# A change to a kernel

A Trainium2 kernel in raw Bass. Each change is traced through the code before it is run; then its result is given, and at the end why.

## The inputs

From the reference program:

~~~python
kernel_name = 'mk_macaron_d1_jaxref_r8_90f061'
~~~

The reference program's inputs, by name, type and shape:

~~~text
L0_attn_x: float32 [8, 1024, 128]
L0_attn_W_in: float32 [128, 772]
L0_attn_conv_w: float32 [512, 4]
L0_attn_conv_b: float32 [512]
L0_attn_dt_bias: float32 [4]
L0_attn_A_log: float32 [4]
L0_attn_D: float32 [4]
L0_attn_norm_w: float32 [256]
L0_attn_W_out: float32 [256, 128]
L0_ffn_router_w: float32 [8, 128]
L0_ffn_w_gate: float32 [8, 128, 256]
L0_ffn_w_up: float32 [8, 128, 256]
L0_ffn_w_down: float32 [8, 256, 128]
~~~

## The kernel

This version passes the check below. Parts that the changes do not touch are left out, as marked.

~~~python
import concourse.bass as bass
from concourse import mybir
from contextlib import ExitStack
P = 128
D = 128
BATCH, SEQ = 8, 1024
N = BATCH * SEQ
TILES = N // P
E = 8
H = 256
XB = 4
T = 512
HALF = TILES // 2
SLOTS = N // T + E - 1
REGION = N // 2 + T
WROW = 2 * H + 2 * D
LN_EPS = 1e-5
INNER = 2 * D
HEADS, HD = 4, 64
STATE = 128
# ... lines 21 to 23 left out
ZW = INNER + HEADS
CT = SEQ // P
# ... lines 26 to 32 left out
AX = mybir.AxisListType
ds = bass.ds
class Chain:
    def __init__(self, eng, sem, base=0):
        self.eng, self.sem, self.base, self.n = eng, sem, base, 0
    def __call__(self, ins):
        ins.then_inc(self.sem, 1)
        self.n += 1
        self.eng.wait_ge(self.sem, self.base + self.n)
def bc(ap, shape):
    return ap.broadcast_to(shape)
def build(nc, io, out):
    ctx = ExitStack()
    with ctx:
        def sb(name, shape, dt=fp32):
            return ctx.enter_context(nc.sbuf_tensor(name, shape, dt))
        def sem(name):
            return ctx.enter_context(nc.semaphore(name))
        banks = [ctx.enter_context(nc.psum_tensor(f"bank{i}", [P, 512], fp32)) for i in range(8)]
        x_sb = sb("x_sb", [P, TILES, D])
        xn_sb = sb("xn_sb", [P, TILES, D])
        ident = sb("ident", [P, P])
        before_bf = sb("before_bf", [P, P], bf16)
        ones_bf = sb("ones_bf", [P, P], bf16)
        upto = sb("upto", [P, P])
        after = sb("after", [P, P])
        ones = sb("ones", [P, P])
        rank8 = sb("rank8", [P, E])
        earlier8 = sb("earlier8", [P, E, E])
        thresh = sb("thresh", [P, N // 2 // T])
        region = sb("region", [P, E])
        region_step = sb("region_step", [P, E])
        zeros = sb("zeros", [P, T // P * D])
        slot_no = sb("slot_no", [P, SLOTS])
        rw_sb = sb("rw_sb", [D, E])
# ... lines 68 to 75 left out
        xd_dram = [nc.dram_tensor(f"x_dispatched{h}", (E * REGION, D), fp32, kind="Internal").ap() for h in range(2)]
# ... lines 77 to 150 left out
            def dve(self, dve, e):
                dve.wait_ge(self.s_raw[e % 2], 48 * (e // 2 + 1))
                if e >= 2:
                    dve.wait_ge(self.s_wst[e % 2], 16 * (e // 2))
                w = self.w_two[e % 2]
                nc.vector.tensor_copy(w[:, 0:WROW], self.w_raw[:, e % 2, :]).then_inc(self.s_high, 1)
                dve.wait_ge(self.s_high, e + 1)
                nc.vector.tensor_tensor(w[:, WROW:], self.w_raw[:, e % 2, :], w[:, 0:WROW].bitcast(fp32),
                                        ALU.subtract).then_inc(self.s_split, 1)
# ... lines 160 to 182 left out
        gate = sb("gate", [P, 2, TILES])
        slots_used = sb("slots_used", [P, 2], i32)
        slot_at = sb("slot_at", [P, 2, 2, SLOTS], i32)
        row = [sb("row1", [P, TILES], i32), sb("row2", [P, TILES], i32)]
        row_y = [sb("row_y1", [P, TILES], i32), sb("row_y2", [P, TILES], i32)]
        def rsqrt(c, r, v, tmp):
            c(nc.vector.tensor_scalar(r.bitcast(i32), v.bitcast(i32), -0.5, float(0x5F3759DF), ALU.mult, ALU.add))
            for _ in range(3):
                c(nc.vector.tensor_tensor(tmp, r, r, ALU.mult))
                c(nc.vector.scalar_tensor_tensor(out=tmp, in0=tmp, scalar=-0.5, in1=v, op0=ALU.mult, op1=ALU.mult))
                c(nc.vector.scalar_tensor_tensor(out=r, in0=tmp, scalar=1.5, in1=r, op0=ALU.add, op1=ALU.mult))
        def scatter(t, sent):
            for k in range(2):
                nc.gpsimd.indirect_dma_start(out=xd_dram[t // HALF], in_=xn_sb[:, t, :], in_offset=None,
                                             out_offset=bass.IndirectOffsetOnAxis(ap=row[k][:, t:t + 1], axis=0)
                                             ).then_inc(sent, 16)
# ... lines 199 to 203 left out
        class Combine:
# ... lines 205 to 210 left out
            def wait_done(self, eng, tiles):
                eng.wait_ge(self.s_both, tiles + self.shift)
# ... lines 213 to 217 left out
            def dve(self, dve, t):
                n = t + self.shift
                dve.wait_ge(self.s_back[n % 4], 32 * (n // 4 + 1))
                y = self.y_in[n % 4]
                nc.vector.scalar_tensor_tensor(out=x_sb[:, t, :], in0=y[0][:], scalar=gate[:, 0, t:t + 1],
                                               in1=x_sb[:, t, :], op0=ALU.mult, op1=ALU.add).then_inc(self.s_one, 1)
# ... lines 224 to 245 stand in the diff
            gsum = tb("gsum", [P, TILES])
            work = tb("work", [P, G, E])
            work2 = tb("work2", [P, G])
            selb = [tb(f"selb{i}", [P, G, E], bf16) for i in range(2)]
            carry = [tb(f"carry{i}", [P, E], bf16) for i in range(2)]
            tsum = tb("tsum", [P, E])
# ... lines 252 to 263 left out
            big = tb("big", [P, HALF, E])
            big2 = tb("big2", [P, HALF])
            s_ms = sem(f"{tag}_moments")
            s_xn = sem(f"{tag}_normed")
            s_tr = sem(f"{tag}_transposed")
            s_xT = sem(f"{tag}_xT_in_sbuf")
# ... lines 270 to 275 stand in the diff
            s_total = sem(f"{tag}_totals")
            s_tread = sem(f"{tag}_totals_read")
# ... lines 278 to 391 stand in the diff
                    c(nc.vector.reciprocal(gsum[:], gsum[:]))
# ... lines 393 to 516 stand in the diff
        def experts_in(tag, besides, tb):
            w_slot = [tb(f"w_slot{i}", [P, 2 * WROW], f32r) for i in range(3)]
            xr = [tb(f"xr{i}", [P, 4, D]) for i in range(XB)]
            xh = [tb(f"xh{i}", [D, T], f32r) for i in range(2)]
            xl = [tb(f"xl{i}", [D, T], f32r) for i in range(2)]
            sg = [tb(f"sg{i}", [P, T]) for i in range(2)]
# ... lines 523 to 565 left out
            with nc.Block() as block:
# ... lines 567 to 610 left out
                def _(pool):
                    for t in range(HALF, TILES):
                        scatter(t, s_sent)
                    pool.wait_ge(s_sent, 16 * 2 * HALF)
                    for s in range(2):
                        pool.wait_ge(s_yo[s], 16 * ((SLOTS + 1 - s) // 2))
                    for t in range(HALF):
                        combine.pool(pool, t)
# ... lines 619 to 729 left out
                def _(dve):
# ... lines 731 to 757 left out
                    for t in range(TOTAL):
# ... lines 759 to 764 left out
                        if 0 <= t - COMBINE < HALF // 2:
                            for n in range(2):
                                combine.dve(dve, 2 * (t - COMBINE) + n)
# ... lines 768 to 777 stand in the diff
            dt = [tb(f"dt{s}", [P, CT, HEADS]) for s in range(2)]
# ... lines 779 to 847 left out
            B = BATCH
# ... lines 849 to 854 stand in the diff
                def _(pool):
                    nc.gpsimd.memset(xTb[0][:, 0:4].bitcast(fp32), 0.0).then_inc(s_zz, 1)
                    nc.gpsimd.memset(xTb[1][:, 0:4].bitcast(fp32), 0.0).then_inc(s_zz, 1)
                    def mask(t):
# ... lines 859 to 862 left out
                        nc.gpsimd.tensor_tensor(dam[t % 2][:], bc(da[b % 2][:, c, :].unsqueeze(2), [P, HEADS, P]),
                                                bc(upto[:].unsqueeze(1), [P, HEADS, P]), ALU.mult).then_inc(s_dm, 1)
                    def skip(t):
# ... lines 866 to 868 left out
                        nc.gpsimd.tensor_tensor(xsd[t % 2][:], tok[t % 2][:, 0:INNER].rearrange("p (h d) -> p h d", d=HD),
                                                bc(d_skip[:].unsqueeze(2), [P, HEADS, HD]), ALU.mult).then_inc(s_xd, 1)
                    mask(0)
                    skip(0)
                    for t in range(TILES):
                        if t + 1 < TILES:
                            mask(t + 1)
# ... lines 876 to 881 stand in the diff
                        for h in range(2):
                            pe.wait_ge(s_xn, 2 * b + h + 1)
                            if b or h:
                                pe.wait_ge(s_ce, 8 * b)
                            for j in range(4):
                                last = pe.transpose(b_acc[h][:, j * P:(j + 1) * P], xn_sb[:, CT * b + 4 * h + j, :], ident[:])
                            last.then_inc(s_tr, 1)
# ... lines 889 to 903 left out
                    def zdt(b, c):
# ... lines 905 to 908 left out
                        for i, (x, w) in enumerate(((0, 0), (0, 1), (1, 0))):
                            last = pe.matmul(b_z[:, 0:ZW], xTb[x][:, at:at + P], wz[w][:], start=(i == 0), stop=(i == 2))
                        last.then_inc(s_z, 1)
                        used[0] += 1
                    used = [0, 0]
                    def z_bank_free(pe):
                        if used[0]:
# ... lines 916 to 921 stand in the diff
                        cs = cT[b % 2]
# ... lines 923 to 925 left out
                        for j, k in enumerate((0, 1, 2)):
                            pe.transpose(b_tok[:, j * P:(j + 1) * P], cs[k][:, cols], ident[:])
                        pe.wait_ge(s_da, b + 1)
                        at = INNER + STATE
# ... lines 930 to 938 stand in the diff
                    def mid(t):
# ... lines 940 to 979 left out
                    for t in range(TILES):
# ... lines 981 to 996 left out
                            project(t - 1)
# ... lines 998 to 1003 stand in the diff
                def _(act):
                    def x_high(b):
                        for h in range(2):
                            act.wait_ge(s_tr, 2 * b + h + 1)
# ... lines 1008 to 1010 left out
                            nc.scalar.activation(xTb[0][:, 4 + 512 * h:516 + 512 * h], b_acc[h][:], ACT.Copy).then_inc(s_xh, 1)
                    def norm(b, h):
                        act.wait_ge(s_lv, b + 1)
                        for t in range(CT * b + 4 * h, CT * b + 4 * h + 4):
                            last = nc.scalar.activation(xn_sb[:, t, :], x_sb[:, t, :], ACT.Identity,
                                                        bias=shb[:, t % CT:t % CT + 1], scale=rsb[:, t % CT:t % CT + 1])
                        last.then_inc(s_xn, 1)
# ... lines 1018 to 1085 left out
                    for t in range(TILES):
# ... lines 1087 to 1098 left out
                                conv_copy(b + ahead, g)
                        if t >= 1:
# ... lines 1101 to 1106 stand in the diff
                            norm(b + 2, 0)
                            norm(b + 2, 1)
                        if more and c == 5:
                            silus(b + 1)
                    y_copy(TILES - 1)
                    out_copy(TILES - 1)
# ... lines 1113 to 1118 stand in the diff
                            combine.dve(dve, t)
                            combine.wait_done(dve, t + 1)
                        ch(nc.vector.bn_stats(st[:, c, :], x_sb[:, t, :]))
                    def normalise(b):
                        for c in range(CT):
                            last = nc.vector.bn_aggr(mvb[:, c, :], st[:, c, :])
                        ch(last)
                        ch(nc.vector.tensor_scalar(var[:], mvb[:, :, 1], LN_EPS, None, ALU.add))
                        if b:
                            dve.wait_ge(s_xn, 2 * b)
# ... lines 1129 to 1237 left out
                    for t in range(TILES):
# ... lines 1239 to 1251 left out
                            finish_rows(b - 1)
                        if b + 2 < B and c == 3:
# ... lines 1254 to 1261 stand in the diff
            with nc.Block() as block:
                @block.gpsimd
                def _(pool):
                    for t in range(HALF, TILES):
                        combine.pool(pool, t)
                @block.vector
                def _(dve):
                    for t in range(HALF, TILES):
                        combine.dve(dve, t)
                @block.sync
                def _(sp):
                    for b in range(BATCH):
                        combine.wait_done(sp, CT * (b + 1))
                        sp.dma_start(out[b * SEQ:(b + 1) * SEQ, :].rearrange("(t p) d -> p t d", p=P),
                                     x_sb[:, CT * b:CT * b + CT, :]).then_inc(s_out, 16)
# ... lines 1277 to 1287 stand in the diff
def kernel(**inputs):
    import numpy as np
# ... lines 1290 to 1292 left out
    given["x"] = given["x"].reshape(N, D)
# ... lines 1294 to 1307 left out
~~~

## The check

Each version is built for the chip and then run in the instruction-level simulator with its race detector on. The run must end, and the outputs must be finite and agree with the reference within bounds. A version can fail by a data race, a semaphore race, a deadlock, NaN or inf, wrong values, a read of memory that it has not written, or a refusal by the build. The simulator fills memory that was never written with NaN and refuses most reads of bytes that still belong to an earlier tile.

## Change 1, to the kernel above

~~~diff
--- before.py
+++ after.py
@@ -224,22 +224,17 @@
                 dve.wait_ge(self.s_one, n + 1)
                 nc.vector.scalar_tensor_tensor(out=x_sb[:, t, :], in0=y[1][:], scalar=gate[:, 1, t:t + 1],
                                                in1=x_sb[:, t, :], op0=ALU.mult, op1=ALU.add).then_inc(self.s_both, 1)
-        def route(tag):
-            with ExitStack() as tmp:
-                tb = lambda name, shape, dt=fp32: tmp.enter_context(nc.sbuf_tensor(f"{tag}_{name}", shape, dt))
-                route_in(tag, tb, Setup(tb) if tag == "r1" else None)
-        def route_in(tag, tb, setup):
-            G = 16
-            XG = G // 4
-            Q = TILES // G
-            QH = Q // 2
+        G = 16
+        XG = G // 4
+        Q = TILES // G
+        QH = Q // 2
+        def router(tag, tb):
             stats = tb("stats", [P, 2, G, 6])
             mv = tb("mv", [P, 2, G, 2])
             var = tb("var", [P, G])
             rstd = tb("rstd", [P, 2, G])
             shift = tb("shift", [P, 2, G])
             ntmp = tb("newton", [P, G])
-            xT = [tb(f"xT{i}", [D, G * P]) for i in range(2)]
             logit = tb("logit", [P, G, E])
             sel = tb("sel", [P, 2, TILES, E])
             best = tb("best", [P, 2, TILES])
@@ -270,6 +265,8 @@
             s_lg = sem(f"{tag}_logits_made")
             s_ch = sem(f"{tag}_chain")
             s_gt = sem(f"{tag}_sigmoid")
+            s_lread = sem(f"{tag}_logits_read")
+            s_cread = sem(f"{tag}_counts_read")
             s_selb = sem(f"{tag}_selected")
             s_cnt = sem(f"{tag}_counted")
             s_row = sem(f"{tag}_rows_known")
@@ -278,114 +275,161 @@
             s_pad = sem(f"{tag}_pads_known")
             s_pw = sem(f"{tag}_pads_written")
             s_sent = sem(f"{tag}_rows_sent")
-            b_x, b_l, b_p = banks[0:4], banks[4:6], banks[6:8]
-            with nc.Block() as block:
-                @block.vector
-                def _(dve):
-                    c = Chain(dve, s_ch)
-                    def moments(q):
-                        i = q % 2
-                        if q >= 2:
-                            dve.wait_ge(s_xn, XG * (q - 1))
-                        if setup:
-                            dve.wait_ge(setup.s_x[q], 32)
-                        for j in range(G):
-                            last = nc.vector.bn_stats(stats[:, i, j, :], x_sb[:, G * q + j, :])
-                        c(last)
-                        for j in range(G):
-                            last = nc.vector.bn_aggr(mv[:, i, j, :], stats[:, i, j, :])
-                        c(last)
-                        c(nc.vector.tensor_scalar(var[:], mv[:, i, :, 1], LN_EPS, None, ALU.add))
-                        rsqrt(c, rstd[:, i, :], var[:], ntmp[:])
-                        nc.vector.scalar_tensor_tensor(out=shift[:, i, :], in0=mv[:, i, :, 0], scalar=-1.0,
-                                                       in1=rstd[:, i, :], op0=ALU.mult, op1=ALU.mult).then_inc(s_ms, 1)
-                    def choose(q):
-                        i = q % 2
-                        tiles = slice(G * q, G * q + G)
-                        full = [P, G, E]
-                        dve.wait_ge(s_lg, q + 1)
-                        c(nc.vector.tensor_copy(logit[:], b_l[i][:, 0:G * E].rearrange("p (j e) -> p j e", e=E)))
-                        for k in range(2):
-                            c(nc.vector.tensor_reduce(best[:, k, tiles], logit[:], AX.X, ALU.max))
-                            c(nc.vector.tensor_tensor(work[:], logit[:], bc(best[:, k, tiles].unsqueeze(2), full), ALU.is_equal))
-                            c(nc.vector.tensor_tensor(work[:], work[:], bc(rank8[:].unsqueeze(1), full), ALU.mult))
-                            c(nc.vector.tensor_reduce(work2[:], work[:], AX.X, ALU.max))
-                            c(nc.vector.tensor_tensor(sel[:, k, tiles, :], work[:], bc(work2[:].unsqueeze(2), full), ALU.is_equal))
-                            if k == 0:
-                                c(nc.vector.scalar_tensor_tensor(out=logit[:], in0=sel[:, 0, tiles, :], scalar=-3e38,
-                                                                 in1=logit[:], op0=ALU.mult, op1=ALU.add))
-                        nc.vector.tensor_tensor(selb[i][:], sel[:, 0, tiles, :], sel[:, 1, tiles, :], ALU.add
-                                                ).then_inc(s_selb, 1)
-                        dve.wait_ge(s_selb, q + 1)
-                        c(nc.vector.tensor_reduce(tsum[:], selb[i][:].rearrange("p t e -> p e t"), AX.X, ALU.add))
-                        if q >= 1:
-                            dve.wait_ge(s_cnt, q)
-                        if q % QH:
-                            c(nc.vector.tensor_tensor(carry[(q + 1) % 2][:], carry[i][:], tsum[:], ALU.add))
-                        else:
-                            c(nc.vector.tensor_copy(carry[(q + 1) % 2][:], tsum[:]))
-                    def place(q):
-                        tiles = slice(G * q, G * q + G)
-                        dve.wait_ge(s_cnt, q + 1)
-                        c(nc.vector.tensor_tensor(at[:], b_p[q % 2][:, 0:G * E].rearrange("p (j e) -> p j e", e=E),
-                                                  bc(region[:].unsqueeze(1), [P, G, E]), ALU.add))
-                        for k in range(2):
-                            c(nc.vector.tensor_tensor(work[:], at[:], sel[:, k, tiles, :], ALU.mult))
-                            c(nc.vector.tensor_reduce(work2[:], work[:], AX.X, ALU.add))
-                            c(nc.vector.tensor_copy(row[k][:, tiles], work2[:]))
-                        nc.vector.tensor_copy(work2[:, 0:1], row[0][:, G * q:G * q + 1]).then_inc(s_row, 1)
-                    def slots(h):
-                        dve.wait_ge(s_total, h + 1)
-                        nc.vector.tensor_copy(count[:], b_p[0][:, G * E:G * E + E]).then_inc(s_tread, 1)
-                        dve.wait_ge(s_tread, h + 1)
-                        c(nc.vector.tensor_tensor(step[:], count[:], region[:], ALU.add))
-                        nc.vector.tensor_copy(pad_at[:, h, :], step[:]).then_inc(s_pad, 1)
-                        ns = [P, E, N // 2 // T]
-                        c(nc.vector.tensor_tensor(cmp8t[:], bc(count[:].unsqueeze(2), ns), bc(thresh[:].unsqueeze(1), ns), ALU.is_gt))
-                        c(nc.vector.tensor_reduce(need[:], cmp8t[:], AX.X, ALU.add))
-                        c(nc.vector.tensor_reduce(total[:], need[:], AX.X, ALU.add))
-                        c(nc.vector.tensor_copy(slots_used[:, h:h + 1], total[:]))
-                        c(nc.vector.tensor_tensor(cmp8[:], bc(need[:].unsqueeze(1), [P, E, E]), earlier8[:], ALU.mult))
-                        c(nc.vector.tensor_reduce(first[:], cmp8[:], AX.X, ALU.add))
-                        c(nc.vector.scalar_tensor_tensor(out=offset[:], in0=first[:], scalar=-float(T), in1=region[:],
-                                                         op0=ALU.mult, op1=ALU.add))
-                        c(nc.vector.tensor_copy(step[:], region_step[:]))
-                        c(nc.vector.scalar_tensor_tensor(out=step[:, 1:], in0=need[:, 0:E - 1], scalar=-float(T),
-                                                         in1=region_step[:, 1:], op0=ALU.mult, op1=ALU.add))
-                        ns = [P, SLOTS, E]
-                        c(nc.vector.tensor_tensor(cmpslot[:], bc(slot_no[:].unsqueeze(2), ns), bc(first[:].unsqueeze(1), ns), ALU.is_ge))
-                        c(nc.vector.tensor_reduce(slotf[:, 0, :], cmpslot[:], AX.X, ALU.add))
-                        c(nc.vector.tensor_scalar(slotf[:, 0, :], slotf[:, 0, :], -1.0, float(P), ALU.add, ALU.mult))
-                        c(nc.vector.tensor_tensor(cmpslot[:], cmpslot[:], bc(step[:].unsqueeze(1), ns), ALU.mult))
-                        c(nc.vector.tensor_reduce(slotf[:, 1, :], cmpslot[:], AX.X, ALU.add))
-                        c(nc.vector.scalar_tensor_tensor(out=slotf[:, 1, :], in0=slot_no[:], scalar=float(T), in1=slotf[:, 1, :],
-                                                         op0=ALU.mult, op1=ALU.add))
-                        c(nc.vector.scalar_tensor_tensor(out=slotf[:, 1, :], in0=slot_no[:], scalar=total[:, 0:1],
-                                                         in1=slotf[:, 1, :], op0=ALU.is_lt, op1=ALU.mult))
-                        c(nc.vector.tensor_copy(slot_at[:, h, :, :], slotf[:]))
-                        full = [P, HALF, E]
-                        tiles = slice(HALF * h, HALF * h + HALF)
-                        for k in range(2):
-                            c(nc.vector.tensor_tensor(big[:], sel[:, k, tiles, :], bc(offset[:].unsqueeze(1), full), ALU.mult))
-                            c(nc.vector.tensor_reduce(big2[:], big[:], AX.X, ALU.add))
-                            c(nc.vector.tensor_tensor(row_y[k][:, tiles], row[k][:, tiles], big2[:], ALU.subtract))
-                    moments(0)
-                    moments(1)
-                    if setup:
-                        dve.wait_ge(setup.s_const, 1)
-                    for q in range(Q):
-                        choose(q)
-                        if q == 0:
-                            place(q)
-                        if q + 2 < Q:
-                            moments(q + 2)
-                        if q > 0:
-                            place(q)
-                        if setup:
-                            for e in range(E // Q * q, E // Q * (q + 1)):
-                                setup.dve(dve, e)
-                        if q % QH == QH - 1:
-                            slots(q // QH)
+            class Router:
+                signals = dict(chain=s_ch, logits_read=s_lread, counts_read=s_cread, turned_read=s_xT, rows=s_row,
+                               chosen=s_selb, sigmoid=s_gt, pads=s_pad, pads_written=s_pw, sent=s_sent, total_read=s_tread)
+                chained = 0
+                xT = None
+                @staticmethod
+                def stats(dve, c, q, tiles):
+                    if q >= 2:
+                        dve.wait_ge(s_xn, XG * (q - 1))
+                    for j in tiles:
+                        last = nc.vector.bn_stats(stats[:, q % 2, j, :], x_sb[:, G * q + j, :])
+                    c(last)
+                @staticmethod
+                def moments(dve, c, q):
+                    i = q % 2
+                    for j in range(G):
+                        last = nc.vector.bn_aggr(mv[:, i, j, :], stats[:, i, j, :])
+                    c(last)
+                    c(nc.vector.tensor_scalar(var[:], mv[:, i, :, 1], LN_EPS, None, ALU.add))
+                    rsqrt(c, rstd[:, i, :], var[:], ntmp[:])
+                    nc.vector.scalar_tensor_tensor(out=shift[:, i, :], in0=mv[:, i, :, 0], scalar=-1.0,
+                                                   in1=rstd[:, i, :], op0=ALU.mult, op1=ALU.mult).then_inc(s_ms, 1)
+                @staticmethod
+                def choose(dve, c, q, bank):
+                    i = q % 2
+                    tiles = slice(G * q, G * q + G)
+                    full = [P, G, E]
+                    dve.wait_ge(s_lg, q + 1)
+                    nc.vector.tensor_copy(logit[:], bank[:, 0:G * E].rearrange("p (j e) -> p j e", e=E)).then_inc(s_lread, 1)
+                    dve.wait_ge(s_lread, q + 1)
+                    for k in range(2):
+                        c(nc.vector.tensor_reduce(best[:, k, tiles], logit[:], AX.X, ALU.max))
+                        c(nc.vector.tensor_tensor(work[:], logit[:], bc(best[:, k, tiles].unsqueeze(2), full), ALU.is_equal))
+                        c(nc.vector.tensor_tensor(work[:], work[:], bc(rank8[:].unsqueeze(1), full), ALU.mult))
+                        c(nc.vector.tensor_reduce(work2[:], work[:], AX.X, ALU.max))
+                        c(nc.vector.tensor_tensor(sel[:, k, tiles, :], work[:], bc(work2[:].unsqueeze(2), full), ALU.is_equal))
+                        if k == 0:
+                            c(nc.vector.scalar_tensor_tensor(out=logit[:], in0=sel[:, 0, tiles, :], scalar=-3e38,
+                                                             in1=logit[:], op0=ALU.mult, op1=ALU.add))
+                    nc.vector.tensor_tensor(selb[i][:], sel[:, 0, tiles, :], sel[:, 1, tiles, :], ALU.add
+                                            ).then_inc(s_selb, 1)
+                    dve.wait_ge(s_selb, q + 1)
+                    c(nc.vector.tensor_reduce(tsum[:], selb[i][:].rearrange("p t e -> p e t"), AX.X, ALU.add))
+                    if q >= 1:
+                        dve.wait_ge(s_cnt, q)
+                    if q % QH:
+                        c(nc.vector.tensor_tensor(carry[(q + 1) % 2][:], carry[i][:], tsum[:], ALU.add))
+                    else:
+                        c(nc.vector.tensor_copy(carry[(q + 1) % 2][:], tsum[:]))
+                @staticmethod
+                def place(dve, c, q, bank):
+                    tiles = slice(G * q, G * q + G)
+                    dve.wait_ge(s_cnt, q + 1)
+                    nc.vector.tensor_tensor(at[:], bank[:, 0:G * E].rearrange("p (j e) -> p j e", e=E),
+                                              bc(region[:].unsqueeze(1), [P, G, E]), ALU.add).then_inc(s_cread, 1)
+                    dve.wait_ge(s_cread, q + 1)
+                    for k in range(2):
+                        c(nc.vector.tensor_tensor(work[:], at[:], sel[:, k, tiles, :], ALU.mult))
+                        c(nc.vector.tensor_reduce(work2[:], work[:], AX.X, ALU.add))
+                        c(nc.vector.tensor_copy(row[k][:, tiles], work2[:]))
+                    nc.vector.tensor_copy(work2[:, 0:1], row[0][:, G * q:G * q + 1]).then_inc(s_row, 1)
+                @staticmethod
+                def slots(dve, c, h, bank):
+                    dve.wait_ge(s_total, h + 1)
+                    nc.vector.tensor_copy(count[:], bank[:, G * E:G * E + E]).then_inc(s_tread, 1)
+                    dve.wait_ge(s_tread, h + 1)
+                    c(nc.vector.tensor_tensor(step[:], count[:], region[:], ALU.add))
+                    nc.vector.tensor_copy(pad_at[:, h, :], step[:]).then_inc(s_pad, 1)
+                    ns = [P, E, N // 2 // T]
+                    c(nc.vector.tensor_tensor(cmp8t[:], bc(count[:].unsqueeze(2), ns), bc(thresh[:].unsqueeze(1), ns), ALU.is_gt))
+                    c(nc.vector.tensor_reduce(need[:], cmp8t[:], AX.X, ALU.add))
+                    c(nc.vector.tensor_reduce(total[:], need[:], AX.X, ALU.add))
+                    c(nc.vector.tensor_copy(slots_used[:, h:h + 1], total[:]))
+                    c(nc.vector.tensor_tensor(cmp8[:], bc(need[:].unsqueeze(1), [P, E, E]), earlier8[:], ALU.mult))
+                    c(nc.vector.tensor_reduce(first[:], cmp8[:], AX.X, ALU.add))
+                    c(nc.vector.scalar_tensor_tensor(out=offset[:], in0=first[:], scalar=-float(T), in1=region[:],
+                                                     op0=ALU.mult, op1=ALU.add))
+                    c(nc.vector.tensor_copy(step[:], region_step[:]))
+                    c(nc.vector.scalar_tensor_tensor(out=step[:, 1:], in0=need[:, 0:E - 1], scalar=-float(T),
+                                                     in1=region_step[:, 1:], op0=ALU.mult, op1=ALU.add))
+                    ns = [P, SLOTS, E]
+                    c(nc.vector.tensor_tensor(cmpslot[:], bc(slot_no[:].unsqueeze(2), ns), bc(first[:].unsqueeze(1), ns), ALU.is_ge))
+                    c(nc.vector.tensor_reduce(slotf[:, 0, :], cmpslot[:], AX.X, ALU.add))
+                    c(nc.vector.tensor_scalar(slotf[:, 0, :], slotf[:, 0, :], -1.0, float(P), ALU.add, ALU.mult))
+                    c(nc.vector.tensor_tensor(cmpslot[:], cmpslot[:], bc(step[:].unsqueeze(1), ns), ALU.mult))
+                    c(nc.vector.tensor_reduce(slotf[:, 1, :], cmpslot[:], AX.X, ALU.add))
+                    c(nc.vector.scalar_tensor_tensor(out=slotf[:, 1, :], in0=slot_no[:], scalar=float(T), in1=slotf[:, 1, :],
+                                                     op0=ALU.mult, op1=ALU.add))
+                    c(nc.vector.scalar_tensor_tensor(out=slotf[:, 1, :], in0=slot_no[:], scalar=total[:, 0:1],
+                                                     in1=slotf[:, 1, :], op0=ALU.is_lt, op1=ALU.mult))
+                    c(nc.vector.tensor_copy(slot_at[:, h, :, :], slotf[:]))
+                    full = [P, HALF, E]
+                    tiles = slice(HALF * h, HALF * h + HALF)
+                    for k in range(2):
+                        c(nc.vector.tensor_tensor(big[:], sel[:, k, tiles, :], bc(offset[:].unsqueeze(1), full), ALU.mult))
+                        c(nc.vector.tensor_reduce(big2[:], big[:], AX.X, ALU.add))
+                        c(nc.vector.tensor_tensor(row_y[k][:, tiles], row[k][:, tiles], big2[:], ALU.subtract))
+                @staticmethod
+                def norm(act, q, h):
+                    i = q % 2
+                    act.wait_ge(s_ms, q + 1)
+                    for j in range(4 * h, 4 * h + 4):
+                        last = nc.scalar.activation(xn_sb[:, G * q + j, :], x_sb[:, G * q + j, :], ACT.Identity,
+                                                    bias=shift[:, i, j:j + 1], scale=rstd[:, i, j:j + 1])
+                    last.then_inc(s_xn, 1)
+                @staticmethod
+                def xT_copy(act, q, h, bank):
+                    xT = Router.xT
+                    if q >= len(xT):
+                        act.wait_ge(s_lg, q - len(xT) + 1)
+                    act.wait_ge(s_tr, XG * q + h + 1)
+                    nc.scalar.activation(xT[q % len(xT)][:, 512 * h:512 * h + 512], bank[:], ACT.Copy).then_inc(s_xT, 1)
+                @staticmethod
+                def turn(pe, q, h, bank):
+                    pe.wait_ge(s_xn, XG * q + h + 1)
+                    if q >= 1:
+                        pe.wait_ge(s_xT, XG * (q - 1) + h + 1)
+                    for j in range(4):
+                        last = pe.transpose(bank[:, j * P:(j + 1) * P], xn_sb[:, G * q + 4 * h + j, :], ident[:])
+                    last.then_inc(s_tr, 1)
+                @staticmethod
+                def logits(pe, q, bank):
+                    xT = Router.xT
+                    if q >= 2:
+                        pe.wait_ge(s_lread, q - 1)
+                    for j in range(G):
+                        if j % 4 == 0:
+                            pe.wait_ge(s_xT, XG * q + j // 4 + 1)
+                        last = pe.matmul(bank[:, j * E:(j + 1) * E], xT[q % len(xT)][:, j * P:(j + 1) * P], rw_sb[:],
+                                         start=True, stop=True)
+                    last.then_inc(s_lg, 1)
+                @staticmethod
+                def counts(pe, q, bank):
+                    pe.wait_ge(s_selb, q + 1)
+                    if q >= 2:
+                        pe.wait_ge(s_cread, q - 1)
+                    if q == QH:
+                        pe.wait_ge(s_tread, 1)
+                    s = selb[q % 2]
+                    out3 = bank[:, 0:G * E]
+                    pe.matmul(out3, before_bf[:], s[:].rearrange("p t e -> p (t e)"), start=True, stop=False)
+                    if q % QH:
+                        pe.matmul(out3.rearrange("p (t e) -> p t e", e=E), ones_bf[:],
+                                  bc(carry[q % 2][:].unsqueeze(1), [P, G, E]), start=False, stop=False)
+                    for j in range(G - 1):
+                        last = pe.matmul(bank[:, (j + 1) * E:G * E].rearrange("p (t e) -> p t e", e=E), ones_bf[:],
+                                         bc(s[:, j:j + 1, :], [P, G - 1 - j, E]), start=False, stop=(j == G - 2))
+                    last.then_inc(s_cnt, 1)
+                @staticmethod
+                def total(pe, h, bank):
+                    pe.wait_ge(s_row, QH * (h + 1))
+                    pe.matmul(bank[:, G * E:G * E + E], ones_bf[:], carry[QH * (h + 1) % 2][:], start=True,
+                              stop=True).then_inc(s_total, 1)
+                @staticmethod
+                def gates(dve, c):
                     dve.wait_ge(s_gt, 1)
                     c(nc.vector.tensor_tensor(gsum[:], gate[:, 0, :], gate[:, 1, :], ALU.add))
                     c(nc.vector.tensor_scalar(gsum[:], gsum[:], 1e-10, None, ALU.add))
@@ -393,124 +437,125 @@
                     for k in range(2):
                         c(nc.vector.scalar_tensor_tensor(out=gate[:, k, :], in0=gate[:, k, :], scalar=0.5, in1=gsum[:],
                                                          op0=ALU.mult, op1=ALU.mult))
+                @staticmethod
+                def sigmoid(act):
+                    act.wait_ge(s_selb, Q)
+                    nc.scalar.activation(gate[:], best[:], ACT.Sigmoid).then_inc(s_gt, 1)
+                @staticmethod
+                def scatter(pool, t):
+                    if t % G == 0:
+                        pool.wait_ge(s_row, t // G + 1)
+                    scatter(t, s_sent)
+                @staticmethod
+                def pads(sp, h):
+                    sp.wait_ge(s_pad, h + 1)
+                    for e in range(E):
+                        at_e = sp.value_load(pad_at[0:1, h, e:e + 1], min_val=0, max_val=E * REGION - T)
+                        sp.dma_start(xd_dram[h][ds(at_e, T), :].rearrange("(p j) d -> p (j d)", p=P),
+                                     zeros[:]).then_inc(s_pw, 16)
+            return Router
+        def route(r, tb, setup, start=0, sent=0):
+            b_x, b_l, b_p = banks[0:4], banks[4:6], banks[6:8]
+            r.xT = [tb(f"xT{i}", [D, G * P]) for i in range(2)]
+            with nc.Block() as block:
+                @block.vector
+                def _(dve):
+                    c = Chain(dve, r.signals["chain"], r.chained)
+                    for q in (start, start + 1):
+                        if setup:
+                            dve.wait_ge(setup.s_x[q], 32)
+                        r.stats(dve, c, q, range(G))
+                        r.moments(dve, c, q)
+                    if setup:
+                        dve.wait_ge(setup.s_const, 1)
+                    if start == QH:
+                        r.slots(dve, c, 0, b_p[0])
+                    for q in range(start, Q):
+                        r.choose(dve, c, q, b_l[q % 2])
+                        if q == start:
+                            r.place(dve, c, q, b_p[q % 2])
+                        if q + 2 < Q:
+                            if setup:
+                                dve.wait_ge(setup.s_x[q + 2], 32)
+                            r.stats(dve, c, q + 2, range(G))
+                            r.moments(dve, c, q + 2)
+                        if q > start:
+                            r.place(dve, c, q, b_p[q % 2])
+                        if setup:
+                            for e in range(E // Q * q, E // Q * (q + 1)):
+                                setup.dve(dve, e)
+                        if q % QH == QH - 1:
+                            r.slots(dve, c, q // QH, b_p[0])
+                    r.gates(dve, c)
                 @block.scalar
                 def _(act):
-                    def norm(q, quarters=range(XG)):
-                        i = q % 2
-                        act.wait_ge(s_ms, q + 1)
-                        for h in quarters:
-                            for j in range(4 * h, 4 * h + 4):
-                                last = nc.scalar.activation(xn_sb[:, G * q + j, :], x_sb[:, G * q + j, :], ACT.Identity,
-                                                            bias=shift[:, i, j:j + 1], scale=rstd[:, i, j:j + 1])
-                            last.then_inc(s_xn, 1)
-                    def xT_copy(q, quarters=range(XG)):
-                        if q >= 2:
-                            act.wait_ge(s_lg, q - 1)
-                        for h in quarters:
-                            act.wait_ge(s_tr, XG * q + h + 1)
-                            nc.scalar.activation(xT[q % 2][:, 512 * h:512 * h + 512], b_x[h][:], ACT.Copy
-                                                 ).then_inc(s_xT, 1)
                     if setup:
                         act.wait_ge(setup.s_x[0], 32)
                     for h in range(XG):
-                        norm(0, [h])
+                        r.norm(act, start, h)
                         if h >= 1:
-                            xT_copy(0, [h - 1])
-                    xT_copy(0, [XG - 1])
+                            r.xT_copy(act, start, h - 1, b_x[h - 1])
+                    r.xT_copy(act, start, XG - 1, b_x[XG - 1])
                     if setup:
                         act.wait_ge(setup.s_x[1], 32)
-                    norm(1)
-                    for q in range(Q):
+                    for h in range(XG):
+                        r.norm(act, start + 1, h)
+                    for q in range(start, Q):
                         if q + 1 < Q:
-                            xT_copy(q + 1)
+                            for h in range(XG):
+                                r.xT_copy(act, q + 1, h, b_x[h])
                         if q + 2 < Q:
                             if setup:
                                 act.wait_ge(setup.s_x[q + 2], 32)
-                            norm(q + 2)
+                            for h in range(XG):
+                                r.norm(act, q + 2, h)
                         if setup and q >= 1:
                             for e in range(E // Q * (q - 1), E // Q * q):
                                 setup.act(act, e)
                     if setup:
                         for e in range(E // Q * (Q - 1), E):
                             setup.act(act, e)
-                    act.wait_ge(s_selb, Q)
-                    nc.scalar.activation(gate[:], best[:], ACT.Sigmoid).then_inc(s_gt, 1)
+                    r.sigmoid(act)
                     if setup:
                         setup.act_end(act)
                 @block.tensor
                 def _(pe):
                     def turn(q):
                         for h in range(XG):
-                            pe.wait_ge(s_xn, XG * q + h + 1)
-                            if q >= 1:
-                                pe.wait_ge(s_xT, XG * (q - 1) + h + 1)
-                            for j in range(4):
-                                last = pe.transpose(b_x[h][:, j * P:(j + 1) * P], xn_sb[:, G * q + 4 * h + j, :], ident[:])
-                            last.then_inc(s_tr, 1)
-                    def logits(q):
-                        if q >= 2:
-                            pe.wait_ge(s_selb, q - 1)
-                        for j in range(G):
-                            if j % 4 == 0:
-                                pe.wait_ge(s_xT, XG * q + j // 4 + 1)
-                            last = pe.matmul(b_l[q % 2][:, j * E:(j + 1) * E], xT[q % 2][:, j * P:(j + 1) * P], rw_sb[:],
-                                             start=True, stop=True)
-                        last.then_inc(s_lg, 1)
-                    def counts(q):
-                        pe.wait_ge(s_selb, q + 1)
-                        if q >= 2:
-                            pe.wait_ge(s_row, q - 1)
-                        if q == QH:
-                            pe.wait_ge(s_tread, 1)
-                        s = selb[q % 2]
-                        out3 = b_p[q % 2][:, 0:G * E]
-                        pe.matmul(out3, before_bf[:], s[:].rearrange("p t e -> p (t e)"), start=True, stop=False)
-                        if q % QH:
-                            pe.matmul(out3.rearrange("p (t e) -> p t e", e=E), ones_bf[:],
-                                      bc(carry[q % 2][:].unsqueeze(1), [P, G, E]), start=False, stop=False)
-                        for j in range(G - 1):
-                            last = pe.matmul(b_p[q % 2][:, (j + 1) * E:G * E].rearrange("p (t e) -> p t e", e=E), ones_bf[:],
-                                             bc(s[:, j:j + 1, :], [P, G - 1 - j, E]), start=False, stop=(j == G - 2))
-                        last.then_inc(s_cnt, 1)
+                            r.turn(pe, q, h, b_x[h])
                     if setup:
                         pe.wait_ge(setup.s_const, 1)
                         pe.wait_ge(setup.s_rw, 16)
-                    turn(0)
-                    logits(0)
-                    turn(1)
-                    for q in range(Q):
-                        if q == 0:
-                            counts(0)
+                    if start == QH:
+                        r.total(pe, 0, b_p[0])
+                    turn(start)
+                    r.logits(pe, start, b_l[start % 2])
+                    turn(start + 1)
+                    for q in range(start, Q):
+                        if q == start:
+                            r.counts(pe, q, b_p[q % 2])
                         if q + 1 < Q:
-                            logits(q + 1)
-                        if q > 0:
-                            counts(q)
+                            r.logits(pe, q + 1, b_l[(q + 1) % 2])
+                        if q > start:
+                            r.counts(pe, q, b_p[q % 2])
                         if q % QH == QH - 1:
-                            pe.wait_ge(s_row, q + 1)
-                            pe.matmul(b_p[0][:, G * E:G * E + E], ones_bf[:], carry[(q + 1) % 2][:], start=True,
-                                      stop=True).then_inc(s_total, 1)
+                            r.total(pe, q // QH, b_p[0])
                         if q + 2 < Q:
                             turn(q + 2)
                 @block.gpsimd
                 def _(pool):
                     if setup:
                         setup.pool(pool)
-                    for t in range(HALF):
-                        if t % G == 0:
-                            pool.wait_ge(s_row, t // G + 1)
-                        scatter(t, s_sent)
-                    pool.wait_ge(s_sent, 16 * 2 * HALF)
+                    for t in range(sent, HALF):
+                        r.scatter(pool, t)
+                    pool.wait_ge(r.signals["sent"], 16 * 2 * HALF)
                 @block.sync
                 def _(sp):
                     if setup:
                         setup.sp(sp)
                     for h in range(2):
-                        sp.wait_ge(s_pad, h + 1)
-                        for e in range(E):
-                            at_e = sp.value_load(pad_at[0:1, h, e:e + 1], min_val=0, max_val=E * REGION - T)
-                            sp.dma_start(xd_dram[h][ds(at_e, T), :].rearrange("(p j) d -> p (j d)", p=P),
-                                         zeros[:]).then_inc(s_pw, 16)
-                    sp.wait_ge(s_pw, 16 * 2 * E)
+                        r.pads(sp, h)
+                    sp.wait_ge(r.signals["pads_written"], 16 * 2 * E)
         def experts(tag, besides):
             with ExitStack() as tmp:
                 experts_in(tag, besides, lambda name, shape, dt=fp32: tmp.enter_context(nc.sbuf_tensor(f"{tag}_{name}", shape, dt)))
@@ -768,10 +813,11 @@
                     combine.wait_done(dve, HALF)
                     if besides:
                         besides.dve_end(dve)
-        def mixer(tmp):
+        def mixer(tmp, r):
             def tb(name, shape, dt=fp32):
                 return tmp.enter_context(nc.sbuf_tensor(name, shape, dt))
             combine = Combine(tb, 0)
+            r.xT = [tb("xT_routed", [D, G * P])]
             xTb = [tb("xT_high", [D, 4 + SEQ], f32r), tb("xT_low", [D, 4 + SEQ], f32r)]
             cT = [[tb(f"cT{s}{k}", [P, SEQ]) for k in range(CH)] for s in range(2)]
             zr = [tb(f"z{s}", [P, CT, ZW]) for s in range(2)]
@@ -849,6 +895,9 @@
             groups = [(k, h) for h in range(2) for k in range(CH)]
             CONVS = [[(1, 3)], [(1, 4)], [(1, 5)], [(1, 6)], [(1, 7)], [], [(2, 0), (2, 1)], [(2, 2)]]
             ZSTEPS = CT // 2
+            STATS, MOMENTS, NORM, TURN, LOGITS, COUNTS, SCATTER = (4, 6), 7, 8, 9, 14, 16, 17
+            def since(t, q, stage):
+                return t - (G * (q + 1) + stage)
             AHEAD = 2 * CT + 4
             with nc.Block() as block:
                 @block.gpsimd
@@ -876,6 +925,11 @@
                             skip(t + 1)
                         if HALF <= t + AHEAD + 2 < TILES:
                             combine.pool(pool, t + AHEAD + 2)
+                        if 0 <= since(t, 0, SCATTER) < G:
+                            r.scatter(pool, since(t, 0, SCATTER))
+                        if since(t, 1, SCATTER) >= 0:
+                            for n in range(2):
+                                r.scatter(pool, G + 2 * since(t, 1, SCATTER) + n)
                 @block.tensor
                 def _(pe):
                     def turn(b):
@@ -916,6 +970,10 @@
                             pe.wait_ge(s_zc, used[0])
                         if used[1]:
                             pe.wait_ge(s_q2, used[1])
+                    g_read = [None]
+                    def g_bank_free(pe):
+                        if g_read[0]:
+                            pe.wait_ge(*g_read[0])
                     def front(t):
                         b, c = divmod(t, CT)
                         cols = slice(c * P, (c + 1) * P)
@@ -930,9 +988,9 @@
                         pe.matmul(b_tok[:, at:at + HEADS], upto[:], da[b % 2][:, c, :], start=True, stop=True)
                         pe.matmul(b_tok[:, at + HEADS:at + 2 * HEADS], ones[:], da[b % 2][:, c, :], start=True,
                                   stop=True).then_inc(s_tk, 1)
-                        if t >= 1:
-                            pe.wait_ge(s_gm, t)
+                        g_bank_free(pe)
                         pe.matmul(b_g[:, 0:P], cs[2][:, cols], cs[3][:, cols], start=True, stop=True).then_inc(s_g, 1)
+                        g_read[0] = (s_gm, t + 1)
                         pe.wait_ge(s_dm, t + 1)
                         pe.matmul(b_seg[:], after[:], dam[t % 2][:].rearrange("p h i -> p (h i)"), start=True,
                                   stop=True).then_inc(s_sg, 1)
@@ -998,6 +1056,20 @@
                         mid(t)
                         if more and c < ZSTEPS:
                             zdt(b + 1, 2 * c + 1)
+                        for q in range(QH):
+                            h = since(t, q, TURN)
+                            if 0 <= h < XG:
+                                g_bank_free(pe)
+                                r.turn(pe, q, h, b_g)
+                                g_read[0] = (r.signals["turned_read"], XG * q + h + 1)
+                            if since(t, q, LOGITS) == 0:
+                                g_bank_free(pe)
+                                r.logits(pe, q, b_g)
+                                g_read[0] = (r.signals["logits_read"], q + 1)
+                            if since(t, q, COUNTS) == 0:
+                                g_bank_free(pe)
+                                r.counts(pe, q, b_g)
+                                g_read[0] = (r.signals["counts_read"], q + 1)
                     turn_y(TILES - 1)
                     project(TILES - 1)
                 @block.scalar
@@ -1101,6 +1173,11 @@
                             out_copy(t - 1)
                         if more and c < ZSTEPS:
                             z_copy(b + 1, 2 * c + 1)
+                        for q in range(QH):
+                            if 0 <= since(t, q, TURN) < XG:
+                                r.xT_copy(act, q, since(t, q, TURN), b_g)
+                            if 0 <= since(t, q, NORM) < XG:
+                                r.norm(act, q, since(t, q, NORM))
                         if more and c == 4:
                             dt_exp(b + 1)
                         if b + 2 < B and c == 4:
@@ -1113,6 +1190,7 @@
                 @block.vector
                 def _(dve):
                     ch = Chain(dve, s_c)
+                    rc = Chain(dve, r.signals["chain"])
                     def residual(t):
                         c = t % CT
                         if t >= HALF:
@@ -1254,8 +1332,20 @@
                             normalise(b + 2)
                         if b + 1 < B and c == 5:
                             dt_end(b + 1)
+                        for q in range(QH):
+                            for n in range(2):
+                                if since(t, q, STATS[n]) == 0:
+                                    r.stats(dve, rc, q, range(CT * n, CT * n + CT))
+                            if since(t, q, MOMENTS) == 0:
+                                r.moments(dve, rc, q)
+                            if since(t, q, LOGITS) == 0:
+                                r.choose(dve, rc, q, b_g)
+                            if since(t, q, COUNTS) == 0:
+                                r.place(dve, rc, q, b_g)
                     finish_scale(B - 1)
                     finish_rows(B - 1)
+                    r.chained = rc.n
+            return G + 2 * max(0, TILES - G * 2 - SCATTER)
         def last_combine():
             combine = Combine(lambda name, shape: sb(f"c2_{name}", shape), 1)
             s_out = sem("c2_stored")
@@ -1277,11 +1367,15 @@
                     sp.wait_ge(s_out, 16 * BATCH)
         with ExitStack() as tmp:
             mixer_weights = MixerWeights(lambda name, shape, dt=fp32: tmp.enter_context(nc.sbuf_tensor(name, shape, dt)))
-            route("r1")
+            with ExitStack() as inner:
+                tb = lambda name, shape, dt=fp32: inner.enter_context(nc.sbuf_tensor(f"r1_{name}", shape, dt))
+                route(router("r1", tb), tb, Setup(tb))
             experts("f1", mixer_weights)
         with ExitStack() as tmp:
-            mixer(tmp)
-        route("r2")
+            r2 = router("r2", lambda name, shape, dt=fp32: tmp.enter_context(nc.sbuf_tensor(f"r2_{name}", shape, dt)))
+            with ExitStack() as inner:
+                sent = mixer(inner, r2)
+            route(r2, lambda name, shape: tmp.enter_context(nc.sbuf_tensor(f"r2_{name}", shape, fp32)), None, QH, sent)
         experts("f2", None)
         last_combine()
 _INS = ['x', 'router_wT', 'w_gate', 'w_up', 'w_down', 'W_in', 'conv_wT', 'conv_bT', 'dt_bias', 'A_log', 'D', 'norm_wT', 'W_out']
~~~

### Trace

1. Hunks in order.
   - `route`/`route_in` become `router(tag, tb)`, which makes tensors, semaphores and a `Router` class. `G, XG, Q, QH` move outward. New semaphores are `s_lread` and `s_cread`. Old `c(...)` reads of the logits and counts banks now increment these.
   - `route(r, tb, setup, start, sent)` holds the old block, can begin at `start`, and scatters `range(sent, HALF)`.
   - `mixer(tmp, r)` allocates `xT_routed` of [D, 2048] fp32.
   - Stage constants `STATS … SCATTER` and `since` are added.
   - Mixer Pool: scatters tiles to `xd_dram`, gated by `s_row`.
   - Mixer PE: `g_bank_free`/`g_read` guard `b_g`; `turn`, `logits`, `counts` use `b_g`.
   - Mixer ACT: `xT_copy` and `norm` of the router.
   - Mixer DVE: chain `rc`, then `stats`, `moments`, `choose`, `place`; `mixer` returns a count.
   - Top level: r1 builds a router and routes it whole. r2 does q 0 and 1 in the mixer, then `route(..., QH, sent)`.

2. Constants. N = 8192, so TILES = 64 and HALF = 32. G = 16, XG = 4, Q = 4, QH = 2, CT = 8. With `since(t, q, stage) = t - (16(q+1) + stage)`, the trips are:
   - stats: t = 20, 22 for q = 0; 36, 38 for q = 1.
   - moments: 23 and 39.
   - norm: 24..27 and 40..43.
   - turn: 25..28 and 41..44.
   - logits/choose: 30 and 46.
   - counts/place: 32 and 48.
   - scatter: q = 0 at 33..48; q = 1 from 49 on.

3. Names inside the class. Does `scatter(t, s_sent)` in the static method call itself? A method body does not see class scope, so it resolves to the outer two-argument `scatter`. In the same way `stats[:, i, j, :]`, `total` and `shift` resolve to tensors of `router`. Closed.

4. r1, which runs first. `choose` now increments `s_lread` and waits `q + 1`. PE `logits` for q = 2 waits `s_lread >= 1` before rewriting `b_l[0]`. The sole increment per q is the copy out of the bank, so this covers the read. `counts` for q = 2 waits `s_cread >= 1`, which covers the read of `b_p[0]`; it also has `s_tread >= 1` for the totals columns. Does the weaker wait expose `selb` or `carry`? `counts(2)` reads `selb[0]`, written before `s_selb` = 3, and it waits for 3. `carry[0]` is not read at q = 2, since 2 % 2 is 0. For q = 3, `carry[1]` is written by `choose(2)` before `choose(3)` increments `s_selb` to 4, through the chain. `choose` waits `s_cnt >= q` before rewriting a carry buffer. `total` still waits `s_row >= 2(h+1)`. Closed.

5. `b_g` in the mixer. The old front wait was `s_gm >= t`, now `g_read[0] = (s_gm, t + 1)` set after front(t), giving the same value when front follows front. At t = 25 the turn waits the last `s_gm`, transposes, and sets `(turned_read, 1)`; ACT increments that with `xT_copy`. At t = 26 the next user of the bank waits for it. At t = 30 logits set `(logits_read, 1)`, incremented by the copy in `choose`. At t = 32 counts set `(counts_read, 1)`, incremented by the add in `place`. All these reads are whole-bank fenced by the reader's completion. The second group's values are 5..8, 2 and 2. Closed on the printed lines.

6. `xT_routed` has one buffer. `xT_copy` for q = 1 has `q >= len(xT)`, so it waits `s_lg >= 1`; the logits of q = 0 are at t = 30, the copy at t = 41. Later in `route`, `len(xT)` is 2 and q = 2 waits `s_lg >= 1`, already met; `xT` there is a new pair of tensors, allocated after the mixer's block and after `inner` closes. Closed.

7. Router norm on ACT writes `xn_sb[0..15]` at t = 24..27. The mixer's own transposes of batches 0 and 1 read those tiles; `x_high` waits `s_tr` for them earlier on ACT. The tiles of `x_sb` read by stats at t = 20 are batch 0. The store of the mixer result into `x_sb` lies in left-out lines, so no finding is drawn there.

8. Pool scatters, q = 0. At t = 33, `r.scatter(pool, 0)` waits `s_row >= 1`, incremented by `place(0)` at t = 32 on DVE. Does waiting here starve DVE? `mask(34)` and `skip(34)` are issued earlier in the t = 33 trip, and `place(0)` belongs to DVE's trip 32. That is in order. Trips to 48 send tiles 0..15.

9. Pool scatters, q = 1. The code is
   `if since(t, 1, SCATTER) >= 0:` then `r.scatter(pool, G + 2 * since(t, 1, SCATTER) + n)`.
   There is no upper bound. t = 49: tiles 16, 17, with wait `s_row >= 2`, met by `place(1)` at DVE trip 48. t = 50: 18, 19. t = 56: since = 7, tiles 30, 31. That completes the first half. t = 57: since = 8, tile 16 + 16 = 32. t = 63 would give 44 and 45.

10. Is anything stopping tile 32? `Router.scatter` has only `if t % G == 0: pool.wait_ge(s_row, t // G + 1)`. For 32 this is `s_row >= 3`. `s_row` of r2 is incremented only by the last copy in `place`. The mixer calls `place` under `for q in range(QH)`, so twice: the value stays 2. The third increment is `place(2)` in `route` with `start` = QH, on DVE after its mixer stream.

11. Could DVE get to `route` while Pool is blocked, if the block boundary were no barrier? Pool at trip 57 has issued `mask(58)` and `skip(58)` before the scatter. `mask(59)` belongs to trip 58, behind the blocked wait. PE front(59) does `pe.wait_ge(s_dm, 60)`, while `s_dm` has at most 59 increments. PE stops at tile 59, so `s_g`, `s_sg` and the results for tiles 59..63 never come; DVE's `place(2)` needs `s_cnt >= 3`, which PE gives in `route` after its own mixer stream. PE is stuck in any case. The cycle is Pool → DVE `place(2)` → PE `counts(2)` → PE front(59) → Pool `mask(59)`.

12. The returned value is `16 + 2 * max(0, 64 - 32 - 17)` = 46. It matches the overrun (16..45 issued), and `range(46, 32)` is empty, so the return confirms rather than bounds the loop. Tiles past 31 are also not yet placed, but the wait stops before their row indices are read.

13. Space. Router tensors now live beside the mixer's: `sel` 4096 bytes, `xT_routed` 8192, and others smaller. The mixer's total is left out and cannot be formed. Deallocation is nested properly: `inner` closes before `route` allocates `xT0` and `xT1`.

14. Ranking. The wait on `s_row >= 3` at Pool trip 57 is certain on every schedule and independent of data. Space and left-out residual lines are only possibilities. The forecast is a hang in the second router's part of the mixer, with Pool waiting for rows of group 2 that are placed only afterwards.

Verdict before the run: it deadlocks (chance of passing: 3 in 100).

### Result

The version deadlocked.

~~~text
DeadlockException: Deadlock detected!
simulate(): machine quiescent with 10 timeline(s) still parked — deadlock:
  Core 0: ACT waits for PE, PE waits for PL, PL waits for DVE, DVE waits for ACT.
  The program has branches, so an instruction said to be still to come may never run.
  Core 0: ACT is stuck at I-14308 (Activation, kernel.py:1123): m_segments (Sem199) is 59 and must be >= 60. PE I-12555 (Matmult, kernel.py:995) would add 1, but PE is stuck at it; 4 more instructions would add to it.
  Core 0: PE is stuck at I-12555 (Matmult, kernel.py:995): m_da_masked (Sem193) is 59 and must be >= 60. PL I-9119 (TensorTensor, kernel.py:912) would add 1, but comes 9 instructions after I-9106, where PL is stuck; 4 more instructions would add to it.
  Core 0: PL is stuck at I-9106 (RegisterMove, just before kernel.py:196): r2_rows_known (Sem173) is 2 and must be >= 3. DVE I-17714 (TensorCopy, kernel.py:338) would add 1, but comes 260 instructions after I-17289, where DVE is stuck; 1 more instruction would add to it.
  Core 0: DVE is stuck at I-17289 (EventSemaphore, just before kernel.py:1253): m_decays (Sem200) is 59 and must be >= 60. ACT I-14308 (Activation, kernel.py:1123) would add 1, but ACT is stuck at it; 4 more instructions would add to it.
  Core 0: SP is stuck at I-17492 (EventSemaphore, just before kernel.py:453): barrier_Pool_Activation_PE_DVE_SP_release (Sem97) is 0 and must be >= 1. PL I-17495 (EventSemaphore) would add 4, but comes 79 ins
~~~

## Trying a fix

Steps 9 to 11 found it: at Pool trip 57 the unbounded scatter asks for tile 32, so r2_rows_known stays at 2 against 3, and m_da_masked stops at 59, parking PE, ACT and DVE. The repair bounds the loop at tile 31 and caps step 12's returned 46.

~~~diff
--- before.py
+++ after.py
@@ -928,5 +928,5 @@
                         if 0 <= since(t, 0, SCATTER) < G:
                             r.scatter(pool, since(t, 0, SCATTER))
-                        if since(t, 1, SCATTER) >= 0:
+                        if 0 <= since(t, 1, SCATTER) < (HALF - G) // 2:
                             for n in range(2):
                                 r.scatter(pool, G + 2 * since(t, 1, SCATTER) + n)
@@ -1346,5 +1346,5 @@
                     finish_rows(B - 1)
                     r.chained = rc.n
-            return G + 2 * max(0, TILES - G * 2 - SCATTER)
+            return min(HALF, G + 2 * max(0, TILES - G * 2 - SCATTER))
         def last_combine():
             combine = Combine(lambda name, shape: sb(f"c2_{name}", shape), 1)
~~~

Trips 49 to 56 now send tiles 16 to 31, and no mixer scatter needs a third row signal. The count returned is 32, so route sends none, and its wait for 1024 matches 32 tiles times two scatters of 16. No space is added. The residual risk is a fault the deadlock hid: the last mixer trips, the start of route at group 2, or an unfenced access in left-out lines. Chance of passing: 85 in 100.

The patched version passed the check.

The pass confirms that the program ends once the second scatter loop stops at tile 31, with values within bounds; the patched version was not run on a chip. The patch cures the fault and gives up none of the change: every scatter of the first half stays in the mixer. The `min(HALF, ...)` hunk was not tested alone and alters no loop, since `range(46, 32)` and `range(32, 32)` are both empty.

## Why change 1 failed

The deciding rule comes from the code: an engine's stream stops at an unmet wait, so a wait must not need an increment that can come only after the work queued behind it. Before the change the scatters ran under `for t in range(HALF)` in the router's own block, asked for at most two row signals, and shared that block with `place`. The Trainium skill's page on debugging hangs names an unsatisfiable set of semaphore waits as a cause, so a chip would hang too (not run).

The trace in hindsight. The verdict before the run was right. Steps 9 and 10 decided it, and step 11's counts (59 masks, front(59) needing 60) match the message. Step 12 is false in "(16..45 issued)": the last tile issued in that loop is 31, since tile 32 is blocked; 16..45 is what 15 trips would have asked for, and 46 is the value returned while the program is built. Step 11 is also wrong to count `s_g` of tile 59 among the signals that never come: in `front(59)` the matmul with `.then_inc(s_g, 1)` stands before `pe.wait_ge(s_dm, t + 1)`, and the message has PE already past it. Step 11's cycle holds through program order, but the reported one closes earlier, with DVE parked on ACT's m_decays before it leaves the mixer. Steps 7 and 13 left `x_sb` and space open because of left-out lines; the patched version's pass shows no fault from either in this check.

To carry over. When a block's work is spread over another loop by stage offsets, compute the first and last trip of each guard and compare the semaphore values its calls wait for with the increments that can come without the work queued behind those waits.
